# A change to a kernel

A Trainium2 kernel in raw Bass. Each change is traced through the code before it is run; then its result is given, and at the end why.

## The inputs

From the reference program:

~~~python
kernel_name = 'mk_decoder_preln_d2_seqx_r8_7e9d53'
~~~

The reference program's inputs, by name, type and shape:

~~~text
x: float32 [64, 64, 128]
ctx_1024: float32 [64, 64, 128]
L0_attn_log_Lam_real: float32 [64]
L0_attn_Lam_imag: float32 [64]
L0_attn_B_real: float32 [64, 128]
L0_attn_B_imag: float32 [64, 128]
L0_attn_C_real: float32 [128, 64]
L0_attn_C_imag: float32 [128, 64]
L0_attn_D: float32 [128]
L0_attn_log_dt: float32 [1]
L0_attn_W_out: float32 [128, 128]
L0_attn_b_out: float32 [128]
L0_ffn_centroids: float32 [8, 128]
L0_ffn_routing_bias: float32 [8]
L0_ffn_Wfc_r: float32 [8, 512, 128]
L0_ffn_Wproj_r: float32 [8, 128, 512]
L0_ffn_Wfc_sh: float32 [2, 512, 128]
L0_ffn_Wproj_sh: float32 [2, 128, 512]
L1_attn_Wq: float32 [512, 128]
L1_attn_Wk: float32 [512, 128]
L1_attn_Wv: float32 [1024, 128]
L1_attn_Wg: float32 [1024, 128]
L1_attn_Wo: float32 [128, 1024]
L1_attn_gn_weight: float32 [1024]
L1_attn_gn_bias: float32 [1024]
L1_xattn_wq: float32 [128, 128]
L1_xattn_bq: float32 [128]
L1_xattn_wk: float32 [128, 128]
L1_xattn_bk: float32 [128]
L1_xattn_wv: float32 [128, 128]
L1_xattn_bv: float32 [128]
L1_ffn_Wg: float32 [128, 8]
L1_ffn_bg: float32 [8]
L1_ffn_W1: float32 [8, 128, 512]
L1_ffn_b1: float32 [8, 512]
L1_ffn_W2: float32 [8, 512, 128]
L1_ffn_b2: float32 [8, 128]
~~~

## The kernel

This version passes the check below. Parts that the changes do not touch are left out, as marked.

~~~python
from contextlib import ExitStack
import math
import numpy as np
import concourse.bass as bass
from concourse import mybir
F32 = mybir.dt.float32
F32R = mybir.dt.float32r
I32 = mybir.dt.int32
ACT = mybir.ActivationFunctionType
ALU = mybir.AluOpType
AXIS = mybir.AxisListType
P = 128
D = 128
BATCH, SEQ = 64, 64
TOKENS = BATCH * SEQ
TILES = TOKENS // P
EPS = 1e-5
def need(eng, sem, value):
    if isinstance(value, int) and value <= 0:
        return
    eng.wait_ge(sem, value)
def skewed(eng, items, depth, step, unroll=2, peeled=1, between=None):
    for s in range(peeled * unroll):
        step(s // unroll, s % unroll)
    if between:
        between()
    with eng.Fori(peeled, items // unroll) as i:
        for k in range(unroll):
            step(i, k)
    for s in range(items, items + depth):
        step(s // unroll, s % unroll)
def live(m, items):
    return not isinstance(m, int) or 0 <= m < items
class Program:
# ... lines 35 to 40 left out
        self.X = self.sbuf("X", [P, TILES, D])
        self.stats = self.sbuf("stats", [P, TILES, 6])
        self.mean = self.sbuf("mean", [P, TILES])
        self.rstd = self.sbuf("rstd", [P, TILES])
        self.var = self.sbuf("var", [P, TILES])
        self.minus_half = self.sbuf("minus_half", [P, TILES])
        self.ident = self.sbuf("ident", [P, P])
# ... lines 48 to 53 left out
    def indirect_transfers(self, groups):
        before, self.indirect_count = self.indirect_count, self.indirect_count + 16 * TOP_K * GTILES * groups // 2
        return self.indirect_done, before
# ... lines 57 to 64 left out
            @block.sync
            def _(sp):
                for low, high in zip(starts, ends):
                    sp.sem_clear(range(low, high))
    def sbuf(self, name, shape, dt=F32, ctx=None):
        return (ctx or self.ctx).enter_context(self.nc.sbuf_tensor(name, shape, dt))
# ... lines 71 to 77 stand in the diff
        var, minus_half, now = g.var, g.minus_half, FIRST if split else TILES
        step = g.sem(f"{name}_ln_stat_step")
        var_ready = g.sem(f"{name}_ln_var_ready")
        filled = g.sem(f"{name}_ln_minus_half_filled")
        rstd_ready = g.sem(f"{name}_ln_rstd_ready")
        st = g.stats
        with nc.Block() as block:
            @block.vector
            def _(dve):
                dve.tensor_tensor(g.mean[:], st[:, :, 1], st[:, :, 4], ALU.add)
                dve.tensor_tensor(diff[:], st[:, :, 1], st[:, :, 4], ALU.subtract)
                dve.tensor_tensor(var[:], st[:, :, 2], st[:, :, 5], ALU.add).then_inc(step, 1)
                dve.wait_ge(step, 1)
                dve.tensor_scalar(g.mean[:], g.mean[:], 0.5, None, ALU.mult)
                dve.tensor_tensor(diff[:], diff[:], diff[:], ALU.mult)
                dve.tensor_scalar(var[:], var[:], 1.0 / D, EPS, ALU.mult, ALU.add).then_inc(step, 1)
                dve.wait_ge(step, 2)
                dve.scalar_tensor_tensor(out=var[:], in0=diff[:], scalar=0.25, in1=var[:],
                                         op0=ALU.mult, op1=ALU.add).then_inc(var_ready, 1)
                if vector:
                    vector(dve)
            if sync:
# ... lines 100 to 105 stand in the diff
                pool.wait_ge(filled, 1)
                pool.wait_ge(var_ready, 1)
                pool.tensor_tensor(g.rstd[:, 0:now], var[:, 0:now], minus_half[:, 0:now], ALU.pow)\
                    .then_inc(rstd_ready, 1)
def rest_of_rstd(g, pool, ready):
    pool.tensor_tensor(g.rstd[:, FIRST:TILES], g.var[:, FIRST:TILES], g.minus_half[:, FIRST:TILES], ALU.pow)\
        .then_inc(ready, 1)
GROUP = 4
GROUPS = TILES // GROUP
# ... lines 115 to 123 left out
def ssm_tables(g, t):
    nc, dram = g.nc, g.dram
    with ExitStack() as ctx:
        def sb(name, shape, dt=F32):
            return g.sbuf(f"ssm_{name}", shape, dt, ctx)
# ... lines 129 to 140 left out
        step = g.sem("ssm_table_step")
# ... lines 142 to 145 left out
        with nc.Block() as block:
            @block.sync
            def _(sp):
                def load_x():
                    for i in range(4):
                        sp.dma_start(g.X[:, 8 * i:8 * i + 8, :],
                                     dram["x"].rearrange("(i p) d -> p i d", p=P)[:, 8 * i:8 * i + 8, :])\
                            .then_inc(t["x_loaded"][i], 16)
                projection.sync(sp, load_x)
            @block.scalar
            def _(act):
# ... lines 157 to 168 left out
                for dst, src in loads:
                    act.dma_start(dst, src).then_inc(loaded, 16)
# ... lines 171 to 174 left out
                nc.scalar.activation(mag[:], lam[:], ACT.Exp, scale=-1.0).then_inc(mag_ready, 1)
# ... lines 176 to 245 left out
            def _(pe):
                def fold():
                    pe.wait_ge(loaded, 16 * 14)
                    pe.wait_ge(c_ready, 1)
                    pe.matmul(folded[0][:, 0:D], c_re_im[:], w_out[:], start=True, stop=True)
                    pe.matmul(folded[1][:, 0:D], c_im_re[:], w_out[:], start=True, stop=True).then_inc(fold_done, 1)
                projection.tensor(pe, fold)
def ssm_phase(g):
    nc = g.nc
    with ExitStack() as ctx:
        def sb(name, shape):
            return g.sbuf(f"ssm_{name}", shape, ctx=ctx)
# ... lines 258 to 264 left out
        xn = [sb(f"xn{k}", [P, GROUP, D]) for k in range(2)]
# ... lines 266 to 275 left out
        S = {k: g.sem(f"ssm_{k}") for k in names}
        batch = lambda ap: ap.rearrange("p (b t) -> p b t", t=SEQ)
        over = lambda ap: ap.unsqueeze(1).to_broadcast([P, GT // SEQ, SEQ])
        N = GROUPS
        with nc.Block() as block:
            @block.vector
            def _(dve):
                def layernorm(s):
# ... lines 284 to 290 left out
                    last.then_inc(S["xn_ready"], 1)
                layernorm(0)
                for s in range(N + 2):
# ... lines 294 to 314 left out
                    if 0 <= m < N:
                        dve.wait_ge(S["out_in_psum"], m + 1)
                        dve.wait_ge(S["bias_added"], m + 1)
                        tiles = g.X[:, GROUP * m:GROUP * m + GROUP, :]
                        dve.tensor_tensor(tiles, bank_o[m % 2][:].rearrange("p (j d) -> p j d", d=D), tiles,
                                          ALU.add).then_inc(S["x_updated"], 1)
                        dve.wait_ge(S["x_updated"], m + 1)
# ... lines 322 to 324 left out
            def _(pool):
                rest_of_rstd(g, pool, S["rstd_ready"])
                for s in range(N + 1):
# ... lines 328 to 333 left out
                    if s < N:
# ... lines 335 to 338 left out
                        pool.tensor_tensor(tiles, tiles, t["b_out"][:].unsqueeze(1).to_broadcast([P, GROUP, D]),
                                           ALU.add).then_inc(S["bias_added"], 1)
            @block.scalar
            def _(act):
                for s in range(N):
                    act.wait_ge(S["xnT_in_psum"], s + 1)
                    need(act, S["out_in_psum"], s - 2)
                    nc.scalar.activation(xnT[s % 3][:], bank_t[s % 2][:], ACT.Copy).then_inc(S["xnT_ready"], 1)
            @block.tensor
            def _(pe):
                def transpose(s):
                    pe.wait_ge(S["xn_ready"], s + 1)
                    need(pe, S["xnT_ready"], s - 1)
                    for j in range(GROUP):
                        last = pe.transpose(bank_t[s % 2][:, j * P:(j + 1) * P], xn[s % 2][:, j, :], g.ident[:])
                    last.then_inc(S["xnT_in_psum"], 1)
                transpose(0)
                for s in range(N + 2):
# ... lines 357 to 368 left out
                    if s < N:
                        pe.wait_ge(S["xnT_ready"], s + 1)
# ... lines 371 to 376 left out
HEADS, HEAD = 16, 8
QUAD = 4
QUADS = BATCH // QUAD
QKEYS = QUAD * SEQ
OCT = 8
OCTS = BATCH // OCT
OKEYS = OCT * SEQ
OTILES = OKEYS // P
class ContextProjection:
# ... lines 386 to 395 left out
    def sync(self, sp, between):
        dram = self.g.dram
        for dst, src in ((self.wk, "xa_wk"), (self.wv, "xa_wv"), (self.bk, "L1_xattn_bk")):
            sp.dma_start(dst[:], dram[src]).then_inc(self.weights, 16)
        def step(i, k):
            s = 2 * i + k
            need(sp, self.done, 2 * (s - 1))
            sp.dma_start(self.ctxT[k][:], dram["ctxT"][:, bass.ds(s * OCT, OCT), :]).then_inc(self.loaded[k], 16)
        skewed(sp, OCTS, 0, step, between=between)
    def tensor(self, pe, between):
        pe.wait_ge(self.weights, 48)
        def step(i, k):
            s = 4 * i + k
            octet, row = k // 2, k % 2 * QUAD
            pe.wait_ge(self.loaded[octet], 16 * (i + 1))
            need(pe, self.copied, s - 1)
            pe.matmul(self.bank_k[k % 2][:, 0:QKEYS], self.wk[:], self.ctxT[octet][:, row:row + QUAD, :],
                      start=True, stop=True)
            for b in range(QUAD):
                for half in range(2):
                    last = pe.matmul(self.bank_v[k % 2][64 * half:64 * half + 64, b, :],
                                     self.ctxT[octet][:, row + b, :], self.wv[:], start=True, stop=True)
            last.then_inc(self.done, 1)
        skewed(pe, QUADS, 0, step, 4, peeled=2, between=between)
    def scalar(self, act):
        act.wait_ge(self.weights, 48)
        g = self.g
        def step(i, k):
            s = 2 * i + k
            act.wait_ge(self.done, s + 1)
            g.nc.scalar.activation(g.kT[:, bass.ds(s * QKEYS, QKEYS)], self.bank_k[k][:, 0:QKEYS], ACT.Identity,
                                   bias=self.bk[:])
            g.nc.scalar.activation(g.v_twice[:, bass.ds(s * QUAD, QUAD), :], self.bank_v[k][:], ACT.Copy)\
                .then_inc(self.copied, 1)
        skewed(act, QUADS, 0, step)
def attention(g, name, projected):
    nc, dram, kT, v_twice = g.nc, g.dram, g.kT, g.v_twice
    with ExitStack() as ctx:
        def sb(n, shape):
            return g.sbuf(f"{name}_{n}", shape, ctx=ctx)
        if projected:
            wq, bq, bv = sb("wq", [D, D]), sb("bq", [D, 1]), sb("bv", [P, D])
            q = [sb(f"q{k}", [D, P]) for k in range(2)]
        else:
            v_rows = [sb(f"v_rows{k}", [P, OCT, D]) for k in range(2)]
# ... lines 441 to 460 stand in the diff
        S = {k: g.sem(f"{name}_{k}") for k in names}
        k_loaded = [g.sem(f"{name}_k_loaded{k}") for k in range(2)]
# ... lines 463 to 484 stand in the diff
                if projected:
                    for dst, src in ((wq[:], dram["xa_wq"]), (bq[:], dram["L1_xattn_bq"]),
                                     (bv[:], dram["L1_xattn_bv"].to_broadcast([P, D]))):
                        sp.dma_start(dst, src).then_inc(S["weights_loaded"], 16)
                def step(i, k):
                    j = 2 * i + k
                    if isinstance(j, int) and j == 1:
                        sp.wait_ge(S["second_cleared"], 1)
                    need(sp, S["scores_in_psum"], OTILES * (j - 1))
                    if not (isinstance(j, int) and j == 0):
                        for h in range(HEADS):
                            load_keys(sp, k, j, h)
                    if not projected:
                        need(sp, S["v_diag_ready"], j - 1)
                        for half in range(2):
                            sp.dma_start(v_rows[k][half * SEQ:(half + 1) * SEQ, :, :],
                                         dram["ctx"].rearrange("b t d -> t b d")[:, bass.ds(j * OCT, OCT), :])\
# ... lines 502 to 504 left out
            def _(pool):
                for k in range(2):
                    pool.memset(v_diag[k][:], 0.0).then_inc(S["v_cleared"], 1)
                pool.memset(ones[:], 1.0).then_inc(S["v_cleared"], 1)
                pool.wait_ge(S["v_cleared"], 3)
                for k in range(2):
                    for half in range(2):
                        pool.memset(v_diag[k][half * SEQ:(half + 1) * SEQ, :, :, half, HEAD:HEAD + 1], 1.0)\
                            .then_inc(S["ones_set"], 1)
                pool.wait_ge(S["ones_set"], 4)
                pool.memset(k_diag[1][:], 0.0).then_inc(S["second_cleared"], 1)
                pool.wait_ge(S["second_cleared"], 1)
                if projected:
                    pool.wait_ge(S["weights_loaded"], 48)
                def step(i, k):
                    j = 2 * i + k
# ... lines 521 to 528 stand in the diff
                        src = src.rearrange("p b (h c d) -> p b h c d", c=2, d=HEAD)[:, :, :, half, :]
# ... lines 530 to 567 stand in the diff
                        need(dve, S["shifted"], m - 1)
                        dve.tensor_reduce(top[b][:], bank_s[b][:], AXIS.X, ALU.max).then_inc(S["top_ready"], 1)
                        dve.wait_ge(S["top_ready"], m + 1)
                        need(dve, S["probT_in_psum"], m - 1)
                        dve.tensor_tensor(prob[b][:], bank_s[b][:],
                                          top[b][:].unsqueeze(2).to_broadcast([P, HEADS, SEQ]), ALU.subtract)\
                            .then_inc(S["shifted"], 1)
                    m = s - 5
                    if live(m, N):
                        dve.wait_ge(S["x_updated"], m + 1)
                        dve.bn_stats(g.stats[:, m, :], g.X[:, m, :])
                skewed(dve, N, 5, step, UNROLL)
            @block.scalar
# ... lines 581 to 588 stand in the diff
                        nc.scalar.activation(xnT[k % 2][:], bank_x[:, 0:P], ACT.Copy).then_inc(S["xnT_ready"], 1)
                    if projected and live(s, N):
                        act.wait_ge(S["q_in_psum"], s + 1)
                        need(act, S["scores_in_psum"], s - 1)
                        nc.scalar.activation(qT[k % 2][:], bank_x[:, P:2 * P], ACT.Identity, bias=bq[:])\
                            .then_inc(S["q_ready"], 1)
                    m = s - 2
                    if live(m, N):
                        act.wait_ge(S["probT_in_psum"], m + 1)
                        need(act, S["mixed_in_psum"], m - 1)
                        nc.scalar.activation(probT[k % 2][:], bank_t[:], ACT.Copy).then_inc(S["probT_ready"], 1)
                    m, b = s - 1, (k - 1) % 2
                    if live(m, N):
# ... lines 602 to 631 stand in the diff
                        pe.matmul(bank_x[:, P:2 * P], wq[:], xnT[k % 2][:], start=True, stop=True)\
                            .then_inc(S["q_in_psum"], 1)
                    m, b = s - 2, (k - 2) % 2
                    if live(m, N):
                        pe.wait_ge(S["exp_ready"], m + 1)
                        need(pe, S["probT_ready"], m)
                        for hp in range(HEADS // 2):
                            last = pe.transpose(bank_t[:, hp, :],
                                                prob[b][:, 2 * hp:2 * hp + 2, :].rearrange("p h t -> p (h t)"),
                                                g.ident[:])
                        last.then_inc(S["probT_in_psum"], 1)
                    m, b = s - 3, (k - 3) % 2
# ... lines 644 to 649 stand in the diff
                            for row in range(2):
                                last = pe.matmul(
                                    bank_o[64 * row:64 * row + 64, 18 * hp:18 * hp + 18],
                                    probT[b][:, hp, 64 * row:64 * row + 64],
                                    v_diag[octet][:, 2 * ((k - 3) % OTILES) + row, hp, :, :].rearrange("p c d -> p (c d)"),
                                    start=True, stop=True)
                        last.then_inc(S["mixed_in_psum"], 1)
                skewed(pe, N, 3, step, UNROLL)
R_HEADS, R_KEY, R_VAL = 8, 64, 128
def retention_tables():
    freq = 1.0 / 10000.0 ** (np.arange(0, R_KEY, 2, dtype=np.float32) / np.float32(R_KEY))
    angle = (np.arange(P) % SEQ).astype(np.float32)[:, None] * freq[None, :].astype(np.float32)
    cos, sin = np.cos(angle.astype(np.float64)), np.sin(angle.astype(np.float64))
    gamma = 1.0 - np.exp2(-5.0 - np.arange(R_HEADS))
    rel = np.arange(SEQ)[None, :] - np.arange(SEQ)[:, None]
# ... lines 665 to 668 left out
def retention_phase(g):
    nc, dram = g.nc, g.dram
    with ExitStack() as ctx:
        def sb(n, shape):
            return g.sbuf(f"ret_{n}", shape, ctx=ctx)
        def ring(n, shape, size=2):
            return [sb(f"{n}{k}", shape) for k in range(size)]
        H, HP, W = R_HEADS, R_HEADS // 2, R_HEADS * R_VAL
# ... lines 677 to 686 left out
        xn, shift = ring("xn", [P, D]), sb("shift", [P, TILES])
# ... lines 688 to 692 left out
        var, rstd = ring("var", [P, H]), ring("rstd", [P, H])
        minus_half = sb("minus_half", [P, H])
        gate, gated = ring("gate", [R_VAL, H, 2 * P]), ring("gated", [R_VAL, H, P])
        ps_qk, ps_vg, ps_t, ps_o = (ctx.enter_context(nc.psum_tensor(f"ret_ps{k}", [P, 1024], F32))
# ... lines 697 to 703 left out
        S = {k: g.sem(f"ret_{k}") for k in names}
        N, UNROLL = TILES, 4
        DVE_HEADS = H // 2
        heads = lambda ap: ap.rearrange("p (h c) -> p h c", c=R_VAL)
# ... lines 708 to 712 left out
        def load(sp):
            for dst, src in ((wv, "ret_wv"), (wqk, "ret_wqk"), (cos, "ret_cos"), (sin, "ret_sin"),
                             (decay, "ret_decay"), (wg, "ret_wg"), (wo, "ret_wo"), (gn_w, "ret_gn_w"),
                             (gn_b, "ret_gn_b")):
                sp.dma_start(dst[:], dram[src]).then_inc(S["loaded"], 16)
        row_statistics(g, "ret", load, split=True)
        with nc.Block() as block:
            @block.gpsimd
            def _(pool):
# ... lines 722 to 725 left out
                def step(i, k):
                    s = UNROLL * i + k
                    m, b = s - 2, k % 2
                    if live(m, N):
                        pool.wait_ge(S["var_ready"], m + 1)
                        need(pool, S["normed_ready"], m - 1)
                        pool.tensor_tensor(rstd[b][:], var[b][:], minus_half[:], ALU.pow).then_inc(S["rstd_ready"], 1)
                    if live(s, N):
                        pool.wait_ge(S["turned_ready"], s + 1)
                        pool.tensor_tensor(qk[k % 2][:], qk[k % 2][:], turned[k % 2][:], ALU.add)\
                            .then_inc(S["qk_ready"], 1)
                skewed(pool, N, 2, step, UNROLL)
            @block.vector
            def _(dve):
                def shifts(tiles):
                    dve.scalar_tensor_tensor(out=shift[:, tiles], in0=g.mean[:, tiles], scalar=-1.0,
                                             in1=g.rstd[:, tiles], op0=ALU.mult, op1=ALU.mult)\
                        .then_inc(S["shift_ready"], 1)
# ... lines 744 to 748 left out
                dve.tensor_reduce(wv_mean[:], wv[:], AXIS.X, ALU.add).then_inc(S["wv_step"], 1)
# ... lines 750 to 752 left out
                dve.tensor_tensor(wv[:], wv[:], wv_mean[:].unsqueeze(2).to_broadcast([D, H, R_VAL]),
                                  ALU.subtract).then_inc(S["wv_ready"], 1)
                flat_wv = wv[:].rearrange("p h c -> p (h c)")
                for low, full, high, ready in ((wqk_low[:], wqk[:], wqk_high[:], S["wqk_high_ready"]),
# ... lines 757 to 759 left out
                    dve.tensor_tensor(low, full, high, ALU.subtract).then_inc(S["w_low_ready"], 1)
                def step(i, k):
# ... lines 762 to 771 left out
                    if live(m, N):
                        dve.wait_ge(S["square_ready"], m + 1)
                        need(dve, S["rstd_ready"], m - 1)
                        dve.tensor_reduce(var[b][:], square[:], AXIS.X, ALU.add).then_inc(S["sum_ready"], 1)
# ... lines 776 to 779 left out
                    if live(m, N):
                        dve.wait_ge(S["qk_in_psum"], m + 1)
                        need(dve, S["qkT_in_psum"], m - 1)
                        src = ps_qk[:].rearrange("p (a e) -> p a e", e=R_KEY)
# ... lines 784 to 787 left out
                    if live(m, N):
                        dve.wait_ge(S["out_in_psum"], m + 1)
                        dve.tensor_tensor(g.X[:, m, :], ps_vg[:, 0:D], g.X[:, m, :], ALU.add)\
                            .then_inc(S["x_updated"], 1)
# ... lines 792 to 815 left out
                    if live(m, N):
                        dve.wait_ge(S["x_updated"], m + 1)
# ... lines 818 to 834 left out
            def _(act):
# ... lines 836 to 841 left out
                act.wait_ge(S["shift_ready"], 1)
                def step(i, k):
                    first, nearest = UNROLL * i + k, k
                    ahead, place = first - 1, (k - 1) % UNROLL
                    s, k = first - 2, (k - 2) % UNROLL
                    m = s - 2
                    if live(m, N):
                        act.wait_ge(S["mixed_in_psum"], m + 1)
                        need(act, S["sum_ready"], m)
                        nc.scalar.activation(square[:], heads(ps_o[:]), ACT.Square).then_inc(S["square_ready"], 1)
# ... lines 852 to 857 left out
                    if live(s, N):
                        act.wait_ge(S["v_in_psum"], s + 1)
                        need(act, S["mixed_in_psum"], s - 1)
                        nc.scalar.activation(v[k % 2][:], heads(ps_vg[:]), ACT.Copy).then_inc(S["v_ready"], 1)
                    m, half = s - 1, (k - 1) % 2
# ... lines 863 to 868 left out
                    if live(ahead, N):
                        act.wait_ge(S["xnT_in_psum"], ahead + 1)
# ... lines 871 to 874 left out
                    if live(first, N):
                        need(act, S["xnT_in_psum"], first - 1)
                        nc.scalar.activation(xn[nearest % 2][:], g.X[:, first, :], ACT.Identity,
                                             bias=shift[:, bass.ds(first, 1)], scale=g.rstd[:, bass.ds(first, 1)])\
                            .then_inc(S["xn_ready"], 1)
                    m = s - 2
                    if live(m, N):
                        act.wait_ge(S["normedT_in_psum"], m + 1)
                        need(act, S["out_in_psum"], m - 1)
                        for h in range(DVE_HEADS, H):
                            last = nc.scalar.activation(gated[k % 2][:, h, :].rearrange("p (r t) -> p r t", r=2),
                                                        of_head(ps_t, h), ACT.Identity,
                                                        bias=gn_b[:, h:h + 1], scale=gn_w[:, h:h + 1])
                        last.then_inc(S["affine_act"], 1)
                skewed(act, N, 4, step, UNROLL, peeled=2, between=lambda: act.wait_ge(S["shift_ready"], 2))
            @block.tensor
            def _(pe):
# ... lines 892 to 908 left out
                def step(i, k):
                    ahead, even = UNROLL * i + k, k % 2
# ... lines 911 to 931 left out
                    if live(m, N):
                        pe.wait_ge(S["gated_ready"], m + 1)
                        pe.wait_ge(S["gate_ready"], m + 2 if live(s, N) else min(m + 2, N))
                        if not live(s, N):
                            pe.wait_ge(S["x_updated"], m)
# ... lines 937 to 954 left out
                    if live(m, N):
                        if not live(s, N):
                            pe.wait_ge(S["qkT_ready"], m + 1)
                        for hp in range(HP):
                            for side, row in ((0, 0), (1, 1), (0, 1), (1, 0)):
                                dims, batch = slice(64 * side, 64 * side + 64), slice(64 * row, 64 * row + 64)
# ... lines 961 to 964 left out
                    if live(m, N):
                        if live(s, N):
                            pe.wait_ge(S["v_ready"], s + 1)
                        else:
                            pe.wait_ge(S["x_updated"], s - 2)
# ... lines 970 to 989 left out
                    if live(ahead, N):
                        pe.wait_ge(S["xn_ready"], ahead + 1)
                        need(pe, S["turned_ready"], ahead)
                        pe.transpose(ps_qk[:, 0:P], xn[even][:], g.ident[:]).then_inc(S["xnT_in_psum"], 1)
# ... lines 994 to 1003 left out
EXPERTS, FFN = 8, 512
FT = FFN // P
BIG = 1.0e38
TOP_K = 2
MOVED = 4
# ... lines 1009 to 1013 left out
def route(g, name, spec, f):
    nc, dram = g.nc, g.dram
    with ExitStack() as own:
        def sb(n, shape):
            return g.sbuf(f"{name}_{n}", shape, ctx=own)
        by_token = [P, TILES, EXPERTS]
        gate_w, gate_b = sb("gate_w", [D, EXPERTS]), sb("gate_b", [P, EXPERTS])
        rank, before, all_ones = sb("rank", [P, EXPERTS]), sb("before", [P, P]), sb("all_ones", [P, P])
        parts, N = spec["parts"], f["tiles"]
        PTILES, V = TILES // parts, parts * EXPERTS
        by_expert = [P, V, PTILES]
        tile_starts, tile_numbers = sb("tile_starts", [P, TILES]), sb("tile_numbers", [1, N])
        xn, xnT = [sb(f"xn_tile{k}", [P, D]) for k in range(4)], [sb(f"xnT{k}", [D, P]) for k in range(4)]
        zeros = sb("zeros", [P, 1024])
        logit, key, score, both = sb("logit", by_token), sb("key", by_token), sb("score", by_token), sb("both", by_token)
        first, second, place = sb("first", by_token), sb("second", by_token), sb("place", by_token)
        top, rec = sb("top", [P, TILES]), sb("rec", [P, TILES])
        ones_row, per_tile, running, over = (sb(k, by_expert) for k in ("ones_row", "per_tile", "running", "over"))
        earlier, count, tiles = sb("earlier", [P, V]), sb("count", [P, V]), sb("tiles", [P, V])
        tile_end, offset = sb("tile_end", [P, V]), sb("offset", [P, V])
        ended, owner = sb("ended", [1, N, EXPERTS]), sb("tile_owner", [1, N])
        bank_x = [own.enter_context(nc.psum_tensor(f"{name}_xT_psum{k}", [P, 512], F32)) for k in range(4)]
# ... lines 1036 to 1040 left out
        S = {k: g.sem(f"{name}_r_{k}") for k in names}
# ... lines 1042 to 1047 left out
        def load(sp):
            for dst, src in loads:
                sp.dma_start(dst, src).then_inc(S["loaded"], 16)
        row_statistics(g, name, load, split=True)
        with nc.Block() as block:
            @block.sync
            def _(sp):
                for dst, src in f["loads"]:
                    sp.dma_start(dst, src).then_inc(f["loaded"], 16)
                sp.wait_ge(S["zeros_set"], 1)
                width = zeros.shape[1]
                for slots in f["slots_x"]:
                    flat = slots.rearrange("(p a) d -> p (a d)", p=P)
                    for c in range(N * D // width):
                        sp.dma_start(flat[:, width * c:width * c + width], zeros[:]).then_inc(S["slots_zeroed"], 16)
                sp.wait_ge(S["slots_zeroed"], 16 * parts * (N * D // width))
            @block.vector
            def _(dve):
# ... lines 1066 to 1070 left out
                def xn_step(i, k):
                    s = 4 * i + k
                    if live(s, TILES):
                        need(dve, S["xnT_in_psum"], s - 3)
                        dve.tensor_scalar(xn[k][:], g.X[:, s, :], g.mean[:, bass.ds(s, 1)],
                                          g.rstd[:, bass.ds(s, 1)], ALU.subtract, ALU.mult)\
                            .then_inc(S["xn_ready"], 1)
# ... lines 1078 to 1143 left out
                for part in range(parts):
                    rows = place[:, tiles_of(part), :]
# ... lines 1146 to 1161 left out
            def _(pool):
                rest_of_rstd(g, pool, S["rstd_ready"])
                pool.memset(zeros[:], 0.0).then_inc(S["zeros_set"], 1)
                pool.memset(all_ones[:], 1.0).then_inc(S["constants_set"], 1)
                pool.memset(f["owner"][:], 0).then_inc(S["constants_set"], 1)
                pool.memset(ones_row[:], 1.0).then_inc(S["constants_set"], 1)
                pool.memset(earlier[:], 0.0).then_inc(S["constants_set"], 1)
            @block.scalar
            def _(act):
                def step(i, k):
                    s = 4 * i + k
                    act.wait_ge(S["xnT_in_psum"], s + 1)
                    need(act, S["logits_in_psum"], s - 3)
                    nc.scalar.activation(xnT[k][:], bank_x[k][:, 0:P], ACT.Copy).then_inc(S["xnT_ready"], 1)
                    if spec["shared"]:
                        nc.scalar.activation(f["xnT"][:, bass.ds(s * P, P)], bank_x[k][:, 0:P], ACT.Copy)\
                            .then_inc(S["kept"], 1)
# ... lines 1179 to 1190 left out
                def step(i, k):
                    s = 4 * i + k
                    if live(s, TILES):
                        pe.wait_ge(S["xn_ready"], s + 1)
                        need(pe, S["kept"] if spec["shared"] else S["xnT_ready"], s - 3)
                        pe.transpose(bank_x[k][:, 0:P], xn[k][:], g.ident[:]).then_inc(S["xnT_in_psum"], 1)
                    m, b = s - 2, (k - 2) % 4
                    if live(m, TILES):
                        pe.wait_ge(S["xnT_ready"], m + 1)
                        pe.matmul(bank_l[:, m, :], xnT[b][:], gate_w[:], start=True, stop=True)\
                            .then_inc(S["logits_in_psum"], 1)
# ... lines 1202 to 1206 left out
class SharedExpert:
    def __init__(self, g, name, ctx, spec, f, e):
        self.g, self.spec, self.f, self.e = g, spec, f, e
        self.hidden = [g.sbuf(f"{name}_hidden{k}", [P, FT, GT], ctx=ctx) for k in range(2)]
        self.bank_h = [ctx.enter_context(g.nc.psum_tensor(f"{name}_hidden_psum{k}", [P, GT], F32)) for k in range(4)]
        self.bank_y = [ctx.enter_context(g.nc.psum_tensor(f"{name}_y_psum{k}", [P, 4, D], F32)) for k in range(2)]
# ... lines 1213 to 1232 left out
        skewed(pe, GROUPS, 1, step, peeled=2)
    def scalar(self, act):
        def step(i, k):
            s = 2 * i + k
            for j in range(FT):
                act.wait_ge(self.up_done, FT * s + j + 1)
                need(act, self.y_in_psum, s - 1)
                self.g.nc.scalar.activation(self.hidden[k][:, j, :], self.bank_h[j][:], self.spec["gelu"])\
                    .then_inc(self.hidden_ready, 1)
        skewed(act, GROUPS, 0, step, peeled=2)
# ... lines 1243 to 1263 left out
        self.xn = [g.sbuf(f"{name}_xn{k}", [P, GTILES, D], ctx=ctx) for k in range(2)]
        self.slots_ready, self.xn_ready = g.sem(f"{name}_slots_ready"), g.sem(f"{name}_xn_ready")
        self.scattered, self.base = g.indirect_transfers(self.groups)
    def gpsimd(self, pool):
        def step(i, k):
            s = 2 * i + k
            self.turn(pool, s, (self.xn_ready, GTILES * (s + 1)), (self.slots_ready, s + 1))
            for t in range(GTILES):
                for n in range(TOP_K):
                    pool.indirect_dma_start(
                        out=self.slots[:, :],
                        out_offset=bass.IndirectOffsetOnAxis(ap=self.group_slots[k][:, n, t:t + 1], axis=0),
                        in_=self.xn[k][:, t, :], in_offset=None).then_inc(self.scattered[k], 16)
# ... lines 1277 to 1302 left out
        self.rows = [g.sbuf(f"{name}_rows{k}", [P, GTILES, TOP_K, D], ctx=ctx) for k in range(2)]
# ... lines 1304 to 1307 left out
        def step(i, k):
            s = 2 * i + k
            self.turn(pool, s, (self.added[1], GTILES * (s - 1)), (self.slots_ready, s + 1))
            for t in range(GTILES):
                for n in range(TOP_K):
                    pool.indirect_dma_start(
                        out=self.rows[k][:, t, n, :], out_offset=None, in_=self.slots[:, :],
                        in_offset=bass.IndirectOffsetOnAxis(ap=self.group_slots[k][:, n, t:t + 1], axis=0))\
                        .then_inc(self.gathered[k], 16)
# ... lines 1317 to 1324 left out
    def add(self, dve, i, k, t, n):
        tile = self.first_tile + GTILES * (2 * i + k) + t
        x = self.g.X[:, tile, :]
        dve.scalar_tensor_tensor(out=x, in0=self.rows[k][:, t, n, :], scalar=self.f[f"weight{n}"][:, bass.ds(tile, 1)],
                                 in1=x, op0=ALU.mult, op1=ALU.add).then_inc(self.added[n], 1)
# ... lines 1330 to 1352 left out
            def _(sp):
                sp.wait_ge(f["loaded"], 16 * len(f["loads"]))
            @block.gpsimd
            def _(pool):
                scatter.gpsimd(pool)
# ... lines 1358 to 1384 left out
                def _(pe):
                    pe.wait_ge(f["loaded"], 16 * len(f["loads"]))
                    shared.tensor(pe)
                @block.scalar
                def _(act):
                    shared.scalar(act)
# ... lines 1391 to 1395 left out
        _, self.held = self.g.nc.values_load_multi_w_load_instructions(
            self.f["owner"][0:1, bass.ds(self.begin + 2 * MOVED * i, LAG + 2 * MOVED)], engines=(self.kind,), min_val=0,
            max_val=EXPERTS - 1, skip_runtime_bounds_check_because="a minimum with EXPERTS - 1 bounds them")
    def of(self, place):
        return self.held[LAG + place]
def run_experts(g, name, spec, f, part, transfers=None):
    nc = g.nc
    biased, N, E0 = spec["b_up"] is not None, f["tiles"], spec["shared"]
    with ExitStack() as ctx:
        other = transfers[0](g, f"{name}_other", ctx, f, transfers[1]) if transfers else None
        def sb(n, shape):
            return g.sbuf(f"{name}_{n}", shape, ctx=ctx)
# ... lines 1408 to 1413 left out
        def ps(n, shape):
            return [ctx.enter_context(nc.psum_tensor(f"{name}_{n}_psum{k}", shape, F32)) for k in range(2)]
        bank_x, bank_h, bank_t, bank_y = ps("x", [P, 512]), ps("h", [P, FFN]), ps("hT", [P, FT, P]), ps("yt", [P, 512])
        names = ("xT_in_psum", "high_ready", "low_ready", "up_done", "biased", "hidden_ready", "hT_in_psum", "hT_ready",
                 "y_in_psum", "y_ready")
        S = {k: g.sem(f"{name}_{k}") for k in names}
# ... lines 1420 to 1424 left out
        with nc.Block() as block:
            @block.sync
            def _(sp):
                def step(i, k):
                    s = 2 * i + k
                    if live(s, N // MOVED):
                        need(sp, S["xT_in_psum"], MOVED * (s - 1))
                        sp.dma_start(x_in[k][:], tiles(f["slots_x"][part])[:, bass.ds(MOVED * s, MOVED), :])\
                            .then_inc(x_loaded[k], 16)
                    m, b = s - 3, (k - 3) % 2
                    if live(m, N // MOVED):
                        sp.wait_ge(S["y_ready"], MOVED * (m + 1))
                        sp.dma_start(tiles(f["slots_y"][part])[:, bass.ds(MOVED * m, MOVED), :], y_out[b][:])\
                            .then_inc(stored[b], 16)
# ... lines 1439 to 1443 left out
                def _(pool):
                    other.gpsimd(pool)
# ... lines 1446 to 1507 left out
            def _(dve):
                owners = Owners(g, mybir.EngineType.DVE, f, part)
                def step(i, k):
# ... lines 1511 to 1526 left out
                    if live(m, N):
# ... lines 1528 to 1530 left out
                        turn, place = (k - 3) // MOVED, (k - 3) % MOVED
# ... lines 1532 to 1548 left out
            def _(pool):
                gather.gpsimd(pool)
            if spec["last"]:
                @block.sync
                def _(sp):
                    def store(first, tiles):
                        sp.dma_start(g.out.rearrange("(i p) d -> p i d", p=P)[:, bass.ds(first, tiles), :],
                                     g.X[:, bass.ds(first, tiles), :]).then_inc(g.stored, 16)
                    store(0, gather.first_tile)
                    def step(i, k):
                        s = 2 * i + k
                        sp.wait_ge(gather.added[1], GTILES * (s + 1))
                        store(gather.first_tile + GTILES * s, GTILES)
                    skewed(sp, gather.groups, 0, step)
                    sp.wait_ge(g.stored, 16 * (1 + gather.groups))
            if shared:
                @block.tensor
                def _(pe):
                    shared.tensor(pe)
                @block.scalar
                def _(act):
                    shared.scalar(act)
# ... lines 1571 to 1701 left out
~~~

## The check

Each version is built for the chip and then run in the instruction-level simulator with its race detector on. The run must end, and the outputs must be finite and agree with the reference within bounds. A version can fail by a data race, a semaphore race, a deadlock, NaN or inf, wrong values, a read of memory that it has not written, or a refusal by the build. The simulator fills memory that was never written with NaN and refuses most reads of bytes that still belong to an earlier tile.

## Change 1, to the kernel above

~~~diff
--- before.py
+++ after.py
@@ -71,7 +71,7 @@
     def banks(self, name, ctx):
         return [ctx.enter_context(self.nc.psum_tensor(f"{name}_bank{b}", [P, 512], F32)) for b in range(8)]
 FIRST = 8
-def row_statistics(g, name, sync=None, vector=None, split=False):
+def row_statistics(g, name, sync=None, vector=None, split=False, tensor=None):
     nc = g.nc
     with ExitStack() as ctx:
         diff = g.sbuf(f"{name}_ln_diff", [P, TILES], ctx=ctx)
@@ -100,6 +100,10 @@
                 @block.sync
                 def _(sp):
                     sync(sp)
+            if tensor:
+                @block.tensor
+                def _(pe):
+                    tensor(pe)
             @block.gpsimd
             def _(pool):
                 pool.memset(minus_half[:], -0.5).then_inc(filled, 1)
@@ -441,20 +445,21 @@
         xn = [sb(f"xn{k}", [P, D]) for k in range(2)]
         xnT = [sb(f"xnT{k}", [D, P]) for k in range(2)]
         qT = q if projected else xnT
-        k_diag = [sb(f"k_diag{k}", [D, HEADS, OCT, SEQ]) for k in range(2)]
+        k_diag = [sb(f"k_diag{k}", [D, HEADS // 2, OCT, SEQ]) for k in range(2)]
         v_diag = [sb(f"v_diag{k}", [P, OCT, HEADS // 2, 2, HEAD + 1]) for k in range(2)]
         top = [sb(f"top{k}", [P, HEADS]) for k in range(2)]
         prob = [sb(f"prob{k}", [P, HEADS, SEQ]) for k in range(2)]
         probT = [sb(f"probT{k}", [P, HEADS // 2, P]) for k in range(2)]
         ones = sb("ones", [P, OCT, HEADS // 2, HEAD])
         recip = sb("recip", [P, HEADS])
-        mixed = sb("mixed", [P, HEADS, HEAD])
+        mixed = [sb(f"mixed{k}", [P, HEADS, HEAD]) for k in range(2)]
+        shift = sb("shift", [P, TILES])
         bank_s = [ctx.enter_context(nc.psum_tensor(f"{name}_scores{k}", [P, HEADS, SEQ], F32)) for k in range(2)]
         bank_t = ctx.enter_context(nc.psum_tensor(f"{name}_probT_psum", [P, HEADS // 2, P], F32))
         bank_o = ctx.enter_context(nc.psum_tensor(f"{name}_mixed_psum", [P, 512], F32))
         bank_x = ctx.enter_context(nc.psum_tensor(f"{name}_xT_psum", [P, 512], F32))
-        names = ("weights_loaded", "first_cleared", "second_cleared", "v_cleared", "ones_set", "xn_ready",
-                 "xnT_in_psum", "xnT_ready", "q_in_psum",
+        names = ("weights_loaded", "first_cleared", "second_cleared", "v_cleared", "ones_set", "shift_ready",
+                 "xn_ready", "xnT_in_psum", "xnT_ready", "q_in_psum",
                  "q_ready", "scores_in_psum", "top_ready", "shifted", "exp_ready", "probT_in_psum",
                  "probT_ready", "mixed_in_psum", "recip_ready", "mixed_ready", "x_updated", "v_diag_ready",
                  "bias_added")
@@ -463,22 +468,27 @@
         v_loaded = [g.sem(f"{name}_v_loaded{k}") for k in range(2)]
         q_ready = S["q_ready"] if projected else S["xnT_ready"]
         N, UNROLL = TILES, 2 * OTILES
-        CLEARED = 4
+        CLEARED = 2
         def load_keys(sp, k, j, h):
             rows = slice(h * HEAD, (h + 1) * HEAD)
             if projected:
                 src = kT[rows, bass.ds(j * OKEYS, OKEYS)].rearrange("p (b t) -> p b t", t=SEQ)
             else:
                 src = dram["ctxT"][rows, bass.ds(j * OCT, OCT), :]
-            sp.dma_start(k_diag[k][rows, h, :, :], src).then_inc(k_loaded[k], 16)
+            sp.dma_start(k_diag[k][rows, h % 8, :, :], src).then_inc(k_loaded[k], 16)
         def clear_first(dve):
-            for h in range(0, HEADS, CLEARED):
+            for h in range(0, HEADS // 2, CLEARED):
                 dve.memset(k_diag[0][:, h:h + CLEARED, :, :], 0.0).then_inc(S["first_cleared"], 1)
         def load_first(sp):
-            for h in range(HEADS):
+            for h in range(HEADS // 2):
                 sp.wait_ge(S["first_cleared"], h // CLEARED + 1)
                 load_keys(sp, 0, 0, h)
-        row_statistics(g, name, load_first, clear_first)
+                load_keys(sp, 0, 0, h + 8)
+        WARM = (16, 12, 8, 6, 6, 6)
+        def warm(pe, count):
+            for _ in range(count):
+                pe.transpose(bank_x[:, 2 * P:3 * P], g.ident[:], g.ident[:])
+        row_statistics(g, name, load_first, clear_first, tensor=lambda pe: warm(pe, 32))
         with nc.Block() as block:
             @block.sync
             def _(sp):
@@ -521,8 +531,6 @@
                     need(pool, S["mixed_in_psum"], OTILES * (j - 1))
                     if not projected:
                         pool.wait_ge(v_loaded[k], 32 * (i + 1))
-                    else:
-                        need(pool, S["bias_added"], OTILES * j)
                     for half in range(2):
                         rows = slice(half * SEQ, (half + 1) * SEQ)
                         src = v_twice[rows, bass.ds(j * OCT, OCT), :] if projected else v_rows[k][rows, :, :]
@@ -530,38 +538,41 @@
                         last = pool.tensor_tensor(v_diag[k][rows, :, :, half, 0:HEAD], src,
                                                   ones[rows, :, :, :], ALU.mult)
                     last.then_inc(S["v_diag_ready"], 1)
+                def add(m, b):
                     if projected:
-                        pool.wait_ge(S["v_diag_ready"], j + 1)
-                        for m in [OTILES * j + t for t in range(OTILES)]:
-                            pool.wait_ge(S["xn_ready"], m + 1)
-                            pool.tensor_tensor(g.X[:, m, :], g.X[:, m, :], bv[:], ALU.add)\
-                                .then_inc(S["bias_added"], 1)
-                skewed(pool, OCTS, 0, step)
+                        pool.wait_ge(S["xn_ready"], m + 1)
+                        pool.tensor_tensor(g.X[:, m, :], g.X[:, m, :], bv[:], ALU.add)\
+                            .then_inc(S["bias_added"], 1)
+                        pool.wait_ge(S["bias_added"], m + 1)
+                    pool.wait_ge(S["mixed_ready"], m + 1)
+                    pool.tensor_tensor(g.X[:, m, :], g.X[:, m, :], mixed[b][:].rearrange("p h c -> p (h c)"),
+                                       ALU.add).then_inc(S["x_updated"], 1)
+                for j in range(OCTS + 2):
+                    before = j - 2
+                    if live(before, OCTS):
+                        pool.wait_ge(S["v_diag_ready"], min(j, OCTS))
+                        for t in range(OTILES):
+                            add(OTILES * before + t, t % 2)
+                    if live(j, OCTS):
+                        need(pool, S["x_updated"], OTILES * (j - 1))
+                        step(j // 2, j % 2)
             @block.vector
             def _(dve):
+                dve.scalar_tensor_tensor(out=shift[:], in0=g.mean[:], scalar=-1.0, in1=g.rstd[:],
+                                         op0=ALU.mult, op1=ALU.mult).then_inc(S["shift_ready"], 1)
                 def step(i, k):
                     s = UNROLL * i + k
-                    m = s - 5
+                    m, b = s - 5, (k - 5) % 2
                     if live(m, N):
                         dve.wait_ge(S["mixed_in_psum"], m + 1)
                         need(dve, S["mixed_ready"], m)
                         out = bank_o[:, 0:HEADS * (HEAD + 1)].rearrange("p (h c) -> p h c", c=HEAD + 1)
                         dve.reciprocal(recip[:], out[:, :, HEAD]).then_inc(S["recip_ready"], 1)
                         dve.wait_ge(S["recip_ready"], m + 1)
-                        need(dve, S["x_updated"], m)
-                        dve.tensor_tensor(mixed[:], out[:, :, 0:HEAD],
+                        need(dve, S["x_updated"], m - 1)
+                        dve.tensor_tensor(mixed[b][:], out[:, :, 0:HEAD],
                                           recip[:].unsqueeze(2).to_broadcast([P, HEADS, HEAD]), ALU.mult)\
                             .then_inc(S["mixed_ready"], 1)
-                        dve.wait_ge(S["mixed_ready"], m + 1)
-                        if projected:
-                            dve.wait_ge(S["bias_added"], m + 1)
-                        dve.tensor_tensor(g.X[:, m, :], g.X[:, m, :], mixed[:].rearrange("p h c -> p (h c)"),
-                                          ALU.add).then_inc(S["x_updated"], 1)
-                    if live(s, N):
-                        need(dve, S["xnT_in_psum"], s - 1)
-                        dve.tensor_scalar(xn[k % 2][:], g.X[:, s, :], g.mean[:, bass.ds(s, 1)],
-                                          g.rstd[:, bass.ds(s, 1)], ALU.subtract, ALU.mult)\
-                            .then_inc(S["xn_ready"], 1)
                     m, b = s - 2, (k - 2) % 2
                     if live(m, N):
                         dve.wait_ge(S["scores_in_psum"], m + 1)
@@ -581,8 +592,10 @@
             def _(act):
                 if projected:
                     act.wait_ge(S["weights_loaded"], 48)
+                act.wait_ge(S["shift_ready"], 1)
                 def step(i, k):
-                    s = UNROLL * i + k
+                    ahead, place = UNROLL * i + k, k
+                    s, k = ahead - 2, (k - 2) % UNROLL
                     if live(s, N):
                         act.wait_ge(S["xnT_in_psum"], s + 1)
                         need(act, S["q_in_psum"] if projected else S["scores_in_psum"], s - 1)
@@ -602,30 +615,37 @@
                         act.wait_ge(S["shifted"], m + 1)
                         nc.scalar.activation(prob[b][:], prob[b][:], ACT.Exp, scale=1.0 / math.sqrt(HEAD))\
                             .then_inc(S["exp_ready"], 1)
-                skewed(act, N, 2, step, UNROLL)
+                    if live(ahead, N):
+                        need(act, S["xnT_in_psum"], ahead - 1)
+                        nc.scalar.activation(xn[place % 2][:], g.X[:, ahead, :], ACT.Identity,
+                                             bias=shift[:, bass.ds(ahead, 1)], scale=g.rstd[:, bass.ds(ahead, 1)])\
+                            .then_inc(S["xn_ready"], 1)
+                skewed(act, N, 4, step, UNROLL)
             @block.tensor
             def _(pe):
-                pe.wait_ge(S["ones_set"], 4)
                 if projected:
                     pe.wait_ge(S["weights_loaded"], 48)
                 def step(i, k):
                     s = UNROLL * i + k
-                    if live(s, N):
-                        pe.wait_ge(S["xn_ready"], s + 1)
-                        need(pe, q_ready, s)
-                        pe.transpose(bank_x[:, 0:P], xn[k % 2][:], g.ident[:]).then_inc(S["xnT_in_psum"], 1)
                     m, b = s - 1, (k - 1) % 2
                     if live(m, N):
                         octet = ((k - 1) // OTILES) % 2
                         pe.wait_ge(k_loaded[octet], 16 * HEADS * (i + (k - 1) // UNROLL + 1))
                         pe.wait_ge(q_ready, m + 1)
                         need(pe, S["shifted"], m - 1)
-                        for row in range(2):
-                            for half in range(2):
-                                heads = slice(8 * half, 8 * half + 8)
+                    if live(s, N):
+                        pe.wait_ge(S["xn_ready"], s + 1)
+                        pe.transpose(bank_x[:, 0:P], xn[k % 2][:], g.ident[:]).then_inc(S["xnT_in_psum"], 1)
+                    if isinstance(s, int) and s < len(WARM):
+                        warm(pe, WARM[s])
+                    if live(m, N):
+                        for half in range(2):
+                            dims, heads = slice(64 * half, 64 * half + 64), slice(8 * half, 8 * half + 8)
+                            for row in range(2):
                                 last = pe.matmul(bank_s[b][64 * row:64 * row + 64, heads, :],
-                                                 qT[b][:, 64 * row:64 * row + 64],
-                                                 k_diag[octet][:, heads, 2 * ((k - 1) % OTILES) + row, :], start=True, stop=True)
+                                                 qT[b][dims, 64 * row:64 * row + 64],
+                                                 k_diag[octet][dims, :, 2 * ((k - 1) % OTILES) + row, :],
+                                                 start=True, stop=True)
                         last.then_inc(S["scores_in_psum"], 1)
                     if projected and live(s, N):
                         pe.wait_ge(S["xnT_ready"], s + 1)
@@ -644,6 +664,8 @@
                     if live(m, N):
                         octet = ((k - 3) // OTILES) % 2
                         pe.wait_ge(S["probT_ready"], m + 1)
+                        if isinstance(m, int) and m == 0:
+                            pe.wait_ge(S["ones_set"], 4)
                         pe.wait_ge(S["v_diag_ready"], 2 * i + (k - 3) // OTILES + 1)
                         need(pe, S["mixed_ready"], m)
                         for hp in range(HEADS // 2):
~~~

### Trace

1. Hunks in order.
- `row_statistics`: a `tensor` callback on PE.
- `k_diag`: head axis 16 to 8. `mixed`: two buffers. New: `shift` and semaphore `shift_ready`.
- `CLEARED` = 2; `load_keys` uses slot `h % 8`; `load_first` is paired.
- `warm` writes `bank_x[:, 2 * P:3 * P]`, 32 times in the statistics block.
- Pool: `add` takes over the residual update; a static loop over j from 0 to 9.
- DVE: writes `shift`; loses xn and the update.
- ACT: writes `xn`, running two tiles ahead.
- PE: `ones_set` wait moved, transpose reordered, `warm` inside steps 0 to 5, scores contract over 64 partitions.

2. Keys. Do the halved slots still form the block-diagonal layout? Head h writes rows 8h..8h+7 of slot h % 8. Heads 0–7 use rows 0–63 and heads 8–15 use rows 64–127, so slot 0 holds heads 0 and 8 in disjoint rows. The matmul slices `dims` to 64 rows, so head 0 sees only its own keys. Four memsets cover 8 slots. For h=7, `h // CLEARED + 1` = 4, the last clear. Sixteen loads bring `k_loaded[0]` to 256 = 16·`HEADS`. `k_diag[1]` is cleared whole on Pool, and sync waits `second_cleared` before j=1. Values are right.

3. Row tiles. The halves start at partitions 0 and 64, two row tiles of the array. The Trainium skill (PSUM page) forbids two row tiles in one bank at once. Half 0 writes heads 0–7, 8·64 = 512 fp32, which is the first bank of `bank_s[b]`; half 1 fills the second bank. The two `row` values are column tiles, on disjoint partitions. No clash there.

4. `shift` and xn. `shift` = mean·(−1)·rstd comes after the statistics block, which, without `split`, fills all 32 columns of rstd. ACT waits `shift_ready` 1. `Identity` with per-partition bias and scale gives (X−mean)·rstd. Slot reuse: tile 2 overwrites `xn[0]` after `xnT_in_psum` ≥ 1. Loop parity: `place` = `ahead` % 8 and k = (place−2) % 8, so `qT[k % 2]` and `probT[k % 2]` match tiles s and s−2. The tail ends at ahead=35, giving probT tile 31, hence depth 4 is enough.

5. Do the engines deadlock at the start?
- ACT emits xn(0), xn(1), then at ahead=2 copies xnT(0), makes q(0) and xn(2).
- PE s=0 needs xn_ready 1. PE s=1 needs q_ready 1 and xn_ready 2, both available, then produces scores(0).
- ACT ahead=3 does xnT(1), then exp(0) once DVE has shifted tile 0.
- PE s=2 transposes tile 2, makes scores(1), and transposes the probabilities of tile 0 after exp_ready 1.
- ACT ahead=4 takes xnT(2) first, then probT(0); PE s=3 uses it.

Every wait has an earlier producer.

6. Pool. j=0 and j=1 build `v_diag`. j=2 adds tiles 0–3, then `step` needs x_updated 4 and mixed_in_psum 4, both already met. Tile 8 needs v_diag_ready 3, made in j=2. j=3 adds tiles 4–7 and builds the fourth, needed by tile 12. At j=9, `min(j, OCTS)` waits 8 and adds tiles 28–31. DVE at m=4 waits x_updated 5 before `bn_stats`; Pool reaches add(4) in j=3 with mixed_ready 5 already given. Progress holds.

7. Residual hazards. The removed DVE waits were mixed_ready, bias_added and x_updated. Pool now waits mixed_ready m+1 before reading `mixed`, and waits its own bias_added before the second in-place add. DVE overwrites `mixed[b]` only after x_updated m−1, so tile m−2 has been consumed. Pool writes X tile m after xn_ready m+1 when `projected`; otherwise mixed_ready m+1 implies the same through the chain xn, transpose, scores. `bn_stats` still waits x_updated m+1.

8. `ones_set` moved. The first reader of `v_diag` is the mixed matmul of tile 0, at PE s=3 in the peeled steps, where m is the integer 0; the wait stands just before it.

9. The statistics-block warm-ups. `g.ident` was already used by the SSM transposes. The target lies in `bank_x`, and no other printed line of that block uses it. Later PE writes follow in order, since matmuls complete in program order.

10. The in-step warm-ups. `bank_x` is `[P, 512]` F32: 2 KiB per partition, exactly one bank. Run s=0:
- `pe.transpose(bank_x[:, 0:P], ...).then_inc(S["xnT_in_psum"], 1)` raises the semaphore to 1.
- `warm(pe, WARM[s])` then issues 16 transposes into columns 256–383, with no wait between.
- ACT, having done xn(0) and xn(1), passes `act.wait_ge(S["xnT_in_psum"], s + 1)` at 1 and reads `bank_x[:, 0:P]`.

Is there an order between the 16 writes and this read? PE's next wait on ACT is `pe.wait_ge(S["xnT_ready"], s + 1)`, or q_ready at the next step, both after the warm-ups. ACT waits on nothing the warm-ups increment, for they increment nothing. The two are unordered.

11. Do disjoint columns excuse it? The PSUM page says that a TensorE write and a ScalarE read of one bank × quadrant collide even on disjoint columns, with no arbitration, and that readers then get wrong data. Both accesses span 128 partitions, so all four quadrants coincide. Before the change the transpose waited `need(pe, q_ready, s)` and the q matmul waits xnT_ready, so PE never wrote this bank while ACT could read it. The pattern repeats at s=1..5 with 12, 8, 6, 6, 6 transposes, in each attention phase.

12. Legality and space. The warm transposes are fp32 into PSUM, and Pool touches only SBUF. `k_diag` falls by 2·16 KiB per partition, while `mixed` and `shift` add 640 bytes. Nothing is refused here.

13. Weighing. Data flow, counts and values all close. The one open fault is the in-step `warm` writing `bank_x` while ACT copies columns 0–127 of the same bank: ordered by nothing, and likely at the first tile, as 16 transposes trail the increment. The forecast is a PSUM bank conflict; the remaining doubt is whether the detector judges by bank or only by bytes.

Verdict before the run: it fails with a data race (chance of passing: 36 in 100).

### Result

The version failed with a data race.

~~~text
PsumBankConflict: PSUM bank conflict (core 0): Activation READ(a0_xT_psum) and the earlier PE WRITE(a0_xT_psum) both use PSUM bank 7, partitions 0-31, and nothing orders them: the earlier instruction is PE instruction #339 and engine Activation is only synchronized with PE instructions through #323.
Prior Instruction I-2077 :  PE Matmult out=[dt.float32@a0_xT_psum_set+256:[[512, 128], [1, 128]]] in=[dt.float32@ident_set:[[128, 128], [1, 128]], dt.float32@ident_set:[[128, 128], [1, 128]]] start_tensor_calc=True stop_tensor_calc=True is_transpose=True tile_size=(128, 128) tile_position=(0, 0) 
Current Instruction I-1778 : ACT Activation wait:S[a0_xnT_in_psum]>=1 out=[dt.float32@a0_xnT0_set:[[128, 128], [1, 128]]] in=[dt.float32@a0_xT_psum_set:[[512, 128], [1, 128]], 0, 1, 0] func=ActivationFunctionType.Copy  update:S[a0_xnT_ready]++1
~~~

## Trying a fix

Steps 10 and 11 found this fault. The message's PE Matmult, #339, writes `a0_xT_psum` from column 256; the ACT Copy waits for `S[a0_xnT_in_psum]>=1`, so it is synchronized only through #323, sixteen instructions earlier, matching `WARM[0]` = 16. The warm-ups must precede the increment and follow ACT's last read.

~~~diff
--- before.py
+++ after.py
@@ -634,9 +634,9 @@
                         pe.wait_ge(q_ready, m + 1)
                         need(pe, S["shifted"], m - 1)
+                    if isinstance(s, int) and s < len(WARM):
+                        warm(pe, WARM[s])
                     if live(s, N):
                         pe.wait_ge(S["xn_ready"], s + 1)
                         pe.transpose(bank_x[:, 0:P], xn[k % 2][:], g.ident[:]).then_inc(S["xnT_in_psum"], 1)
-                    if isinstance(s, int) and s < len(WARM):
-                        warm(pe, WARM[s])
                     if live(m, N):
                         for half in range(2):
~~~

For s = 1 to 5 the warm-ups now follow the wait for `q_ready` at s, so ACT has finished with `bank_x` for the previous tile. The real transpose follows them in PE order, and its increment covers them before ACT reads. At s = 0 ACT has read nothing there. No count or buffer changes and no wait is added, so no deadlock arises from the move. The remaining risk is another fault that the first one hid. Chance of passing: 88 in 100.

The patched version passed the check.

The pass confirms that the moved warm-ups conflict with no ACT read; the patched version was not run on a chip. The patch cures the fault and keeps all the warm-ups. It gives up the overlap of the in-step warm-ups with ACT's copy, since `xnT_in_psum` now rises only after them. The warm-ups in the statistics block need no mending: no ACT work that reads `bank_x` is in that block.

## Why change 1 failed

The PSUM page of the Trainium skill sets the rule: a TensorE write and a ScalarE read must not meet in one bank × quadrant, even at disjoint columns. Before the change `need(pe, q_ready, s)` held the next transpose, and the wait for `xnT_ready` held the q matmul, until ACT had read. A chip would be exposed too: that page measured the error, mostly with wrong data read. This kernel on a chip: not run.

The trace in hindsight. The forecast was right. Step 10 decided it, by finding that the 16 transposes after the increment are tied to ACT by nothing; step 11 supplied the rule for disjoint columns.

One slip: step 7 says "The removed DVE waits were mixed_ready, bias_added and x_updated". The `x_updated` wait before the write of `mixed` was not removed: `need(dve, S["x_updated"], m)` became m−1. The list also omits `need(dve, S["xnT_in_psum"], s - 1)`, which moved to ACT with the writing of `xn`. Neither alters the finding.

The doubt left in step 13, bank or bytes, is settled: between two engines in PSUM the checker judges by bank and partitions, not by bytes. The patched version passed with the same warm-ups in the same columns, so their place in the order was the fault.

To carry over. When filler matmuls are added after an instruction that signals a reader on another engine, check whether they write the PSUM bank that reader is about to read: other columns of the bank give no protection, and the signal does not cover later writes.
